# A change to a kernel

A Trainium2 kernel in raw Bass. Each change is traced through the code before it is run; then its result is given, and at the end why.

## The inputs

The reference program's inputs, by name, type and shape:

~~~text
x: float32 [8, 112, 512]
ctx_2048: float32 [8, 375, 512]
mask_Bx1xSxS2_ff0: float32 [8, 1, 112, 375]
L0_xattn_ln1_scale: float32 [512]
L0_xattn_ln1_offset: float32 [512]
L0_xattn_wq1: float32 [512, 2048]
L0_xattn_bq1: float32 [2048]
L0_xattn_wk1: float32 [512, 2048]
L0_xattn_bk1: float32 [2048]
L0_xattn_wv1: float32 [512, 2048]
L0_xattn_bv1: float32 [2048]
L0_xattn_wo1: float32 [2048, 512]
L0_xattn_bo1: float32 [512]
L0_xattn_bias_k1: float32 [1, 1, 16, 128]
L0_xattn_bias_v1: float32 [1, 1, 16, 128]
L0_xattn_ln2_scale: float32 [512]
L0_xattn_ln2_offset: float32 [512]
L0_xattn_wq2: float32 [512, 2048]
L0_xattn_bq2: float32 [2048]
L0_xattn_wk2: float32 [512, 2048]
L0_xattn_bk2: float32 [2048]
L0_xattn_wv2: float32 [512, 2048]
L0_xattn_bv2: float32 [2048]
L0_xattn_wo2: float32 [2048, 512]
L0_xattn_bo2: float32 [512]
L0_xattn_bias_k2: float32 [1, 1, 16, 128]
L0_xattn_bias_v2: float32 [1, 1, 16, 128]
L0_xattn_ln_mlp_scale: float32 [512]
L0_xattn_ln_mlp_offset: float32 [512]
L0_xattn_w_fc1: float32 [512, 2048]
L0_xattn_b_fc1: float32 [2048]
L0_xattn_w_fc2: float32 [2048, 512]
L0_xattn_b_fc2: float32 [512]
L1_xattn_Wq: float32 [512, 512]
L1_xattn_bq: float32 [512]
L1_xattn_Wk: float32 [512, 128]
L1_xattn_bk: float32 [128]
L1_xattn_Wv: float32 [512, 128]
L1_xattn_bv: float32 [128]
L1_xattn_Wo: float32 [512, 512]
L1_xattn_bo: float32 [512]
L1_xattn_gamma: float32 [512]
L1_xattn_beta: float32 [512]
~~~

## The kernel

This version passes the check below. Parts that the changes do not touch are left out, as marked.

~~~python
from contextlib import ExitStack
import numpy as np
import concourse.bass as bass
from concourse import mybir
from concourse.alu_op_type import AluOpType as ALU
F32 = mybir.dt.float32
F32R = mybir.dt.float32r
ACT = mybir.ActivationFunctionType
AX = mybir.AxisListType
P = 128
B, S, D = 8, 112, 512
T = 375
T1 = T + 1
C = D // P
LAYERS = 2
H, HD = 16, 128
G = 4
HG = H // G
TILES = [(0, 128), (128, 128), (256, T1 - 256)]
NT = len(TILES)
# ... lines 21 to 23 left out
KV, HS = 8, 16
# ... lines 25 to 29 left out
SETS = LAYERS * G
BODIES = SETS * B
MLP_BLOCK = SETS * 4
LAST_BLOCK = MLP_BLOCK + 2 * MG
SCALE0 = float(HD) ** -0.5
SCALE1 = float(HS) ** -0.5
# ... lines 36 to 42 stand in the diff
P_FC1 = P_NORM + 3 * 2 * C
P_BK1 = P_FC1 + F // P
P_ALL = P_BK1 + 1
def build(nc, x_d, ctx_d, mask_d, w_d, wkv_d, par_d, pick_d, rows_d, wrow_d, gb_d, out_d, stop_after=None):
    st = ExitStack()
    with st:
# ... lines 49 to 56 left out
        x_sb = sb("x_sb", [S, B, D])
        hT = sb("hT", [P, C, B, S])
        w_split = sb("w_split", [P, 4, 2, 4 * D], F32R)
        w_raw = sb("w_raw", [P, 2, 4 * D])
        ctx_raw = sb("ctx_raw", [P, 2, C, T])
# ... lines 62 to 73 left out
        kbias_s = sb("kbias_s", [P, 2, H], F32R)
        v_all = sb("v_all", [P, 2 * NT * D])
        v_sb = v_all[:, :].rearrange("p (s i n) -> p s i n", s=2, i=NT)
        q_sb = sb("q_sb", [S, D])
        p_sb = sb("p_sb", [S, 2 * J, NT * P])
        kh_s = sb("kh_s", [P, 2, T1], F32R)
        pT_sb = f32(kh_s[:, :, :].rearrange("p l t -> p (l t)"))[:, 0:2 * NT * S].rearrange("p (s n) -> p s n", s=2)
        hn = v_sb[0:S, 0, 0:2, :]
        gelu = v_sb[:, 0, 0:2, 0:HB * S]
        ident = sb("ident", [P, P])
        par = sb("par", [P, P_ALL])
        wrow = sb("wrow", [P, 3, D])
        bo_bc = sb("bo_bc", [S, D])
        stats = sb("stats", [S, B, 6])
        mv = sb("mv", [S, B, 2])
# ... lines 89 to 93 left out
        wkv_raw = w_raw[:, 0, 0:2 * C * P].rearrange("p (k c n) -> p k c n", k=2, c=C)
# ... lines 95 to 101 left out
        VW = NT * KV * 2 * HS
        v_wide = v_all[:, 0:2 * VW].rearrange("p (s i k n) -> p s i k n", s=2, i=NT, k=KV)
        PT = NT * J * S
        raw = w_raw[:, :, :].rearrange("p s n -> p (s n)")
# ... lines 106 to 120 left out
        x_loaded, par_loaded, out_stored, consts = sem("x_loaded"), sem("par_loaded"), sem("out_stored"), sem("consts")
        waited = sem("waited")
        ctx_loaded = [sem("ctx_loaded0"), sem("ctx_loaded1")]
        w_loaded = [sem("w_loaded0"), sem("w_loaded1")]
        mask_loaded = [sem("mask_loaded0"), sem("mask_loaded1")]
        bo_loaded, wrow_loaded, gb_loaded, wkv_loaded = sem("bo_loaded"), sem("wrow_loaded"), sem("gb_loaded"), sem("wkv_loaded")
        pick_loaded = sem("pick_loaded")
        by_sp = {n: sem(n) for n in ("rows_loaded0", "rows_loaded1")}
        rows_loaded = list(by_sp.values())
        by_pe = {n: sem(n) for n in ("q_mm", "qt_mm", "k_mm", "s_mm", "t_mm", "pv_mm", "v_mm", "y_mm", "ht_mm",
                                     "fc1_mm", "fc2_mm", "vc_mm", "kc_mm", "s1_mm", "t1_mm", "pv1_mm",
                                     "pick_mm", "z_mm")}
# ... lines 133 to 145 stand in the diff
            for s in sems.values():
                eng.sem_inc(s, CREDIT)
        def settle(eng):
            eng.sem_inc(waited, 1)
        def w_of(kind, lo):
            return w_split[:, kind, lo, :].rearrange("p (c n) -> p c n", c=4)
        WV, WQ, WK, WO = range(4)
        W1, W2 = 0, 1
        LQ, LO = 0, 1
        block = st.enter_context(nc.Block())
        @block.sync
        def _(sp):
            def context(n, b, slot):
# ... lines 159 to 169 stand in the diff
                with sp.Fori(0, G) as g:
                    w = lay * G + g
                    sp.wait_ge(q_out, w * B + CREDIT)
                    sp.wait_ge(v_out, w * B * NT + CREDIT)
                    sp.wait_ge(v_row, w * B + CREDIT)
                    sp.dma_start(wrow[:, :, :], wrow_d[w].partition_broadcast(P)).then_inc(wrow_loaded, 16)
                    for j in range(2, 6):
                        sp.wait_ge(w_lo, 16 * w + 4 * (j - 1) + CREDIT)
                        sp.dma_start(w_raw[:, j % 2, :], w_d[4 * w + j]).then_inc(w_loaded[j % 2], 16)
                    with sp.Fori(0, B // 2 - 1) as bp:
                        for bb in range(2):
                            context(w * B + 2 * bp + bb + 2, 2 * bp + bb + 2, bb)
                    for bb in range(2):
                        context(w * B + B + bb, bb, bb)
            if stop_after == "L0":
                sp.wait_ge(y_add, BODIES + CREDIT)
                sp.dma_start(out_d.rearrange("b s d -> s b d"), x_sb[:, :, :]).then_inc(out_stored, 16)
                sp.wait_ge(out_stored, 16)
                for s in range(2):
                    sp.wait_ge(ctx_loaded[s], 16 * (BODIES // 2 + 1))
                    sp.wait_ge(w_loaded[s], 16 * (MLP_BLOCK // 2 + 1))
                return
            sp.wait_ge(bo_add, LAYERS * B + CREDIT)
            sp.dma_start(bo_bc[:, :], rows_d[LAYERS, :].partition_broadcast(S)).then_inc(bo_loaded, 16)
            with sp.Fori(0, MG) as m:
                for j in range(2):
                    sp.wait_ge(w_lo, 4 * (MLP_BLOCK + 2 * m + j + 1) + CREDIT)
                    sp.dma_start(w_raw[:, j, :], w_d[MLP_BLOCK + 2 * m + j + 2]).then_inc(w_loaded[j], 16)
            sp.wait_ge(bo_add, (LAYERS + 1) * B + CREDIT)
            sp.dma_start(bo_bc[:, :], rows_d[LAYERS + 1, :].partition_broadcast(S)).then_inc(bo_loaded, 16)
            sp.dma_start(wrow[:, :, :], wrow_d[SETS].partition_broadcast(P)).then_inc(wrow_loaded, 16)
            for s in range(2):
                sp.dma_start(mask_sb[:, s, :], mask_d[s]).then_inc(mask_loaded[s], 16)
            sp.wait_ge(w_lo, 4 * (LAST_BLOCK + 1) + CREDIT)
            sp.dma_start(wkv_raw, wkv_d).then_inc(wkv_loaded, 16)
            sp.wait_ge(hm_lo, 2 * C + CREDIT)
            sp.dma_start(pick_raw, pick_d).then_inc(pick_loaded, 16)
            def keys_of(i):
                sp.wait_ge(k1_lo, i + 1 + CREDIT)
                for k in range(KV):
                    kv = ORDER[k]
                    sp.wait_ge(kh_out, KV * i + k - 1 + CREDIT)
                    for part in range(4):
                        first = kv % 2 * 4 * HS + part * HS
                        sp.dma_start(k_rows[k % 2][first:first + HS, :], f32(kh_s[kv * HS:(kv + 1) * HS, part % 2, 1:T1])
                                     ).then_inc(rows_loaded[k % 2], 16)
            sp.wait_ge(w_lo, 4 * (LAST_BLOCK + 2) + CREDIT)
# ... lines 217 to 229 left out
            for b in range(B):
                sp.wait_ge(fin, b + 1 + CREDIT)
                sp.dma_start(out_d[b], x_sb[:, b, :]).then_inc(out_stored, 16)
            sp.wait_ge(out_stored, 16 * B)
        @block.gpsimd
        def _(pool):
# ... lines 236 to 243 left out
            def add_bias_rows(times):
                pool.wait_ge(bo_loaded, (times + 1) * 16)
                for b in range(B):
                    pool.wait_ge(hn_out, times * B + b + 1 + CREDIT)
                    pool.tensor_tensor(x_sb[:, b, :], x_sb[:, b, :], bo_bc[:, :], ALU.add).then_inc(bo_add, 1)
            def body(n, bb, g):
                pool.wait_ge(v_out, NT * n + 1 + CREDIT)
                settle(pool)
                pool.tensor_copy(v_sb[0:1, bb, 0, :], wrow[0:1, 2, :]).then_inc(v_row, 1)
                for h in range(HG):
                    pool.wait_ge(s_mm, HG * n + h - 1 + CREDIT)
                    settle(pool)
                    pool.tensor_copy(kT_s[:, h % 2, :, 0:1], f32(kbias_s[:, :, bass.ds(g * HG + h, 1)])).then_inc(k_col, 1)
            with pool.Fori(0, LAYERS) as lay:
                add_bias_rows(lay)
                pool.wait_ge(kbias, 2 * lay + 2 + CREDIT)
                settle(pool)
                with pool.Fori(0, G) as g:
                    w = lay * G + g
                    pool.wait_ge(wrow_loaded, (w + 1) * 16)
# ... lines 264 to 271 left out
            pool.wait_ge(g_lo, MG * FT * 2 + CREDIT)
            pool.memset(f32(own[:, 0:at[1]]), 0.0).then_inc(wide_zero, 1)
            pool.memset(v_all[:, 0:2 * VW], 0.0).then_inc(wide_zero, 1)
            for s in range(2 * J):
                pool.memset(p_sb[:, s, T:NT * P], 0.0).then_inc(wide_zero, 1)
            def take_x(b):
                pool.wait_ge(ht_mm, (LAYERS + 1) * B + b + CREDIT)
                settle(pool)
                pool.tensor_copy(xb_sb.unsqueeze(1), x_sb[:, bass.ds(b, 1), :]).then_inc(x_taken, 1)
                pool.tensor_tensor(x_sb[:, bass.ds(b, 1), :], x_sb[:, bass.ds(b, 1), :], bo_bc[:, :].unsqueeze(1),
                                   ALU.add).then_inc(bo_add, 1)
            pool.wait_ge(bo_loaded, (LAYERS + 2) * 16)
            pool.wait_ge(m_add, MG * B + CREDIT)
            take_x(0)
            def context_lo(i, slot):
                pool.wait_ge(ctx_hi, BODIES + i + 1 + CREDIT)
                settle(pool)
                pool.tensor_tensor(ctx_s[:, slot, 1, :, 1:T1], ctx_raw[:, slot], f32(ctx_s[:, slot, 0, :, 1:T1]),
                                   ALU.subtract).then_inc(ctx_lo, 1)
            def keys_out(i, ks, ctxs):
                for k in ks:
                    kv = ORDER[k]
                    rows = slice(kv % 2 * 4 * HS, (kv % 2 + 1) * 4 * HS)
                    if kv % 2:
                        pool.wait_ge(kh_out, KV * i + k + CREDIT)
                        pool.wait_ge(ctx_lo, BODIES + ctxs + CREDIT)
# ... lines 298 to 300 left out
                    settle(pool)
# ... lines 302 to 307 left out
            with pool.Fori(0, B // 2 - 1) as t:
# ... lines 309 to 311 left out
                    keys_out(i + 1, range(0, 4), i + 2)
                    context_lo(i + 2, bb)
                    keys_out(i + 1, range(4, KV), i + 3)
            keys_out(B - 1, range(KV), B)
# ... lines 316 to 322 stand in the diff
                    cols = slice(c * D, (c + 1) * D)
                    act.activation(w_split[:, kind, 0, cols], w_raw[:, slot, cols], ACT.Copy).then_inc(w_hi, 1)
            def split_context(n, slot, loads):
                act.wait_ge(ctx_loaded[slot], 16 * loads)
                act.wait_ge(k_mm, HG * (n - 1) + CREDIT)
                act.activation(ctx_s[:, slot, 0, :, 1:T1], ctx_raw[:, slot], ACT.Copy).then_inc(ctx_hi, 1)
            def split_h(n, b):
                act.wait_ge(q_mm, n + CREDIT)
                settle(act)
                act.activation(hb_s[:, 0], hT[:, :, b, :], ACT.Copy).then_inc(hb_hi, 1)
            def key_hi(n, h, lay, g):
                act.wait_ge(k_mm, HG * n + h + 1 + CREDIT)
                act.wait_ge(s_mm, HG * n + h - 1 + CREDIT)
                settle(act)
                act.activation(kT_s[:, h % 2, 0, 1:T1], k_ps[h % 2][:, 1:T1], ACT.Identity,
                               bias=par[:, bass.ds(lay * P_LAYER + P_BK + g * HG + h, 1)]).then_inc(k_hi, 1)
            def exps(n, h):
                act.wait_ge(max_done, HG * n + h + 1 + CREDIT)
# ... lines 341 to 343 left out
            def probs_out(n, h):
                act.wait_ge(t_mm, HG * n + h + 1 + CREDIT)
                act.wait_ge(pv_mm, HG * n + h - 1 + CREDIT)
                act.activation(pT_sb[:, h % 2, :], t_ps[:, 0:NT * S], ACT.Copy).then_inc(pt_out, 1)
            def heads_hi(n):
                act.wait_ge(pv_mm, HG * (n + 1) + CREDIT)
                act.wait_ge(y_mm, n + CREDIT)
                act.activation(oT_s[:, 0], o_ps[:, 0:HG * S].rearrange("p (h q) -> p h q", h=HG),
                               ACT.Copy).then_inc(o_hi, 1)
            def queries_hi(n, bk, scale):
# ... lines 354 to 383 stand in the diff
                    act.wait_ge(ht_mm, times * B + 2 * i + 1 + CREDIT)
                    settle(act)
                    for c in range(C):
                        cols = a_ps[:, c * S:(c + 1) * S]
                        if par_at is None:
                            act.activation(hT[:, c, 2 * i, :], cols, ACT.Copy).then_inc(ht_even, 1)
                        else:
# ... lines 391 to 417 stand in the diff
            input_out(LAYERS, P_NORM + LAYERS * 2 * C)
            act.wait_ge(ht_even, B * C // 2 * (LAYERS + 1) + CREDIT)
            act.wait_ge(ht_odd, B * C // 2 * (LAYERS + 1) + CREDIT)
            act.wait_ge(y_mm, BODIES + CREDIT)
            for c in range(C):
                for half in range(2):
# ... lines 424 to 429 stand in the diff
                        k = half * FT + f
                        cols = slice(half * HB * S, (half + 1) * HB * S)
                        act.wait_ge(fc1_mm, 2 * FT * m + k + 1 + CREDIT)
                        act.wait_ge(g_lo, 2 * FT * m + k - 1 + CREDIT)
                        settle(act)
                        act.activation(gelu[:, k % 2, :], bank[k % 4][:, 0:HB * S], ACT.Gelu,
                                       bias=par[:, bass.ds(P_FC1 + m * FT + f, 1)]).then_inc(gelu_done, 1)
                        act.wait_ge(gelu_done, 2 * FT * m + k + 1 + CREDIT)
                        act.activation(g_s[:, 0, f, cols], gelu[:, k % 2, :], ACT.Copy).then_inc(g_hi, 1)
                split_block(W1, 0, MLP_BLOCK // 2 + m + 2)
                act.wait_ge(fc2_mm, B * (m + 1) + CREDIT)
                split_block(W2, 1, MLP_BLOCK // 2 + m + 2)
# ... lines 442 to 447 left out
            def split_context1(i, slot, loads):
                act.wait_ge(ctx_loaded[slot], 16 * loads)
                act.wait_ge(kc_mm, i - 1 + CREDIT)
                act.activation(ctx_s[:, slot, 0, :, 1:T1], ctx_raw[:, slot], ACT.Copy).then_inc(ctx_hi, 1)
            def input_hi(i):
                act.wait_ge(ht_mm, (LAYERS + 1) * B + i + 1 + CREDIT)
                act.wait_ge(q_mm, BODIES + i + CREDIT)
                act.activation(hb_s[:, 0], b_ps[:, 0:C * S].rearrange("p (c q) -> p c q", c=C), ACT.Copy).then_inc(hb_hi, 1)
            def keys1_hi(i):
                act.wait_ge(kc_mm, i + 1 + CREDIT)
                act.wait_ge(kh_out, KV * i + CREDIT)
                act.activation(kh_s[:, 0, 1:T1], c_ps[:, 1:T1], ACT.Identity, bias=par[:, P_BK1:P_BK1 + 1]).then_inc(k1_hi, 1)
# ... lines 460 to 470 left out
            def probs1_out(i, slot, k, t):
                if t == 0:
                    act.wait_ge(pv1_mm, 2 * i + SLOT_FREE[k] + CREDIT)
                act.wait_ge(t1_mm, NT * (KV * i + k) + t + 1 + CREDIT)
                act.activation(pT1[slot][k][:, t, :], t1_ps[t][:, 0:J * S], ACT.Copy).then_inc(pt1_out, 1)
            def sums_wide(i, slot, last):
                act.wait_ge(z1_inv, i + 1 + CREDIT)
                act.wait_ge(qt_mm, BODIES + i + (1 if last else 2) + CREDIT)
                act.activation(rz_wide, zsum1[:, slot].unsqueeze(3).broadcast_to([S, J, KV, HS]), ACT.Copy).then_inc(z_wide, 1)
            def sums_out(i):
                act.wait_ge(z_mm, i + 1 + CREDIT)
                act.wait_ge(o_lo, BODIES + i + CREDIT)
                act.activation(on_sb[:, :], b_ps[:, 0:J * S], ACT.Copy).then_inc(z_out, 1)
            def heads1_hi(i):
                act.wait_ge(o_norm, i + 1 + CREDIT)
                act.wait_ge(y_mm, BODIES + i + CREDIT)
# ... lines 487 to 535 left out
        def _(pe):
# ... lines 537 to 545 left out
            def values(n, i, slot, w, part=None):
                first, rows = TILES[i]
                if i == 0:
                    pe.wait_ge(ctx_lo, n + 1 + CREDIT)
                    pe.wait_ge(w_lo, 16 * w + 4 + CREDIT)
                out = (a_ps, b_ps, a_ps)[i]
                if i == 2 and (part is None or 0 in part):
                    pe.wait_ge(v_out, NT * n + 1 + CREDIT)
                mm = product(out[0:rows, :], [
                    (lambda l, c=c: ctx_s[:, slot, l, c, first:first + rows], lambda l, c=c: w_of(WV, l)[:, c, :])
                    for c in range(C)], part)
                if part is None or C - 1 in part:
                    mm.then_inc(v_mm, 1)
            def queries(n, kind):
                pe.wait_ge(hb_lo, n + 1 + CREDIT)
                product(a_ps[0:S, :], [(lambda l, c=c: hb_s[:, l, c, :], lambda l, c=c: w_of(kind, l)[:, c, :])
                                       for c in range(C)]).then_inc(q_mm, 1)
            def queries_turn(n, out):
                pe.wait_ge(q_out, n + 1 + CREDIT)
# ... lines 565 to 567 left out
            def keys(n, h, slot):
                pe.wait_ge(k_lo, HG * n + h - 1 + CREDIT)
# ... lines 570 to 572 left out
            def scores(n, h):
                pe.wait_ge(qt_lo, n + 1 + CREDIT)
                pe.wait_ge(k_lo, HG * n + h + 1 + CREDIT)
# ... lines 576 to 578 left out
            def probs_turn(n, h):
                pe.wait_ge(p_norm, HG * n + h + 1 + CREDIT)
                pe.wait_ge(pt_out, HG * n + h + CREDIT)
                for t in range(NT):
                    mm = pe.transpose(t_ps[:, t * S:(t + 1) * S], p_sb[:, h % 2, t * P:(t + 1) * P], ident[0:S, 0:S])
                mm.then_inc(t_mm, 1)
            def head_out(n, h, slot):
                pe.wait_ge(pt_out, HG * n + h + 1 + CREDIT)
                if h == 0:
                    pe.wait_ge(v_out, NT * (n + 1) + CREDIT)
                    pe.wait_ge(v_row, n + 1 + CREDIT)
                    pe.wait_ge(o_lo, n + CREDIT)
                for t, (_, rows) in enumerate(TILES):
                    mm = pe.matmul(o_ps[:, h * S:(h + 1) * S], v_sb[0:rows, slot, t, h * P:(h + 1) * P],
                                   pT_sb[0:rows, h % 2, t * S:(t + 1) * S], start=(t == 0), stop=(t == NT - 1))
                mm.then_inc(pv_mm, 1)
            def project(n, kind, bk=b_ps):
# ... lines 596 to 602 stand in the diff
                queries(n, WQ)
                pe.wait_ge(w_lo, 16 * w + 12 + CREDIT)
                keys(n, 0, bb)
                pe.wait_ge(y_add, n + CREDIT)
                queries_turn(n, b_ps)
                keys(n, 1, bb)
                scores(n, 0)
                keys(n, 2, bb)
                scores(n, 1)
                probs_turn(n, 0)
                keys(n, 3, bb)
# ... lines 614 to 635 stand in the diff
                for b in range(B):
                    pe.wait_ge(hn_out, times * B + b + 1 + CREDIT)
                    if b % 2:
                        pe.wait_ge(ht_odd, C * (times * B // 2 + b // 2) + CREDIT)
                    else:
                        pe.wait_ge(ht_even, C * (times * B // 2 + b // 2) + CREDIT)
                    for c in range(C):
# ... lines 643 to 663 stand in the diff
            with pe.Fori(0, MG) as m:
                pe.wait_ge(w_lo, 4 * (MLP_BLOCK + 2 * m + 1) + CREDIT)
                for half in range(2):
                    for f in range(FT):
                        k = half * FT + f
                        cols = slice(half * HB * S, (half + 1) * HB * S)
                        if k < FT * 2:
                            pe.wait_ge(hm_lo, 2 * C + CREDIT)
# ... lines 672 to 675 left out
                pe.wait_ge(w_lo, 4 * (MLP_BLOCK + 2 * m + 2) + CREDIT)
                for b in range(B):
                    pe.wait_ge(g_lo, 2 * FT * m + (FT if b < HB else 2 * FT) + CREDIT)
                    pe.wait_ge(m_add, B * m + b - 1 + CREDIT)
                    product(bank[4 + b % 2][0:S, :], [
                        (lambda l, f=f: g_s[:, l, f, b * S:(b + 1) * S], lambda l, f=f: w_of(W2, l)[:, f, :])
                        for f in range(FT)]).then_inc(fc2_mm, 1)
            pe.wait_ge(ht_even, B * C // 2 * (LAYERS + 1) + CREDIT)
            pe.wait_ge(ht_odd, B * C // 2 * (LAYERS + 1) + CREDIT)
# ... lines 685 to 690 left out
            def keys1(i, slot):
                pe.wait_ge(y_add, BODIES + i - 1 + CREDIT)
                pe.wait_ge(ctx_lo, BODIES + i + 1 + CREDIT)
                product(c_ps[:, 0:T1], [(lambda l, c=c: wk1_s[:, l, c, :], lambda l, c=c: ctx_s[:, slot, l, c, :])
                                        for c in range(C)]).then_inc(kc_mm, 1)
            def queries1(i):
                pe.wait_ge(hb_lo, BODIES + i + 1 + CREDIT)
                product(b_ps[0:S, :], [(lambda l, c=c: hb_s[:, l, c, :], lambda l, c=c: w_of(LQ, l)[:, c, :])
                                       for c in range(C)]).then_inc(q_mm, 1)
            def values1(i, slot, loads):
                pe.wait_ge(k1_lo, i + 1 + CREDIT)
                pe.wait_ge(ctx_loaded[slot], 16 * loads)
# ... lines 703 to 708 left out
            def pick_pair(i, c):
                if c == 0:
                    pe.wait_ge(qt_lo, BODIES + i + 1 + CREDIT)
# ... lines 712 to 715 left out
                for l in range(2):
                    first = c * P + 2 * HS * (1 - l)
# ... lines 718 to 813 left out
            pe.wait_ge(w_lo, 4 * (LAST_BLOCK + 2) + 1 + CREDIT)
# ... lines 815 to 817 left out
            values1(0, 0, BODIES // 2 + 1)
            queries_turn(BODIES, b_ps)
# ... lines 820 to 828 left out
            with pe.Fori(0, B // 2 - 1) as t:
                for bb in range(2):
                    body1(2 * t + bb, bb, BODIES // 2 + t + 1 + bb, False)
            for bb in range(2):
                body1(B - 2 + bb, bb, BODIES // 2 + B // 2, bb == 1)
# ... lines 834 to 840 stand in the diff
            def split_block(kind, slot, blocks, chunks=range(4)):
                for c in chunks:
                    cols = slice(c * D, (c + 1) * D)
                    low(w_split[:, kind, 0, cols], w_split[:, kind, 1, cols], w_raw[:, slot, cols], w_hi, 4 * blocks + c + 1, w_lo)
            def split_context(n, slot):
                low(ctx_s[:, slot, 0, :, 1:T1], ctx_s[:, slot, 1, :, 1:T1], ctx_raw[:, slot], ctx_hi, n + 1, ctx_lo)
            def split_h(n, b):
                low(hb_s[:, 0], hb_s[:, 1], hT[:, :, b, :], hb_hi, n + 1, hb_lo)
            def add_out(n, b, bk=b_ps):
                dve.wait_ge(y_mm, n + 1 + CREDIT)
                dve.tensor_tensor(x_sb[:, b, :], x_sb[:, b, :], bk[0:S, :], ALU.add).then_inc(y_add, 1)
            def queries_out(n, bk=a_ps):
                dve.wait_ge(q_mm, n + 1 + CREDIT)
                dve.tensor_tensor(q_sb[:, :], bk[0:S, :], wrow[0:S, 0, :], ALU.add).then_inc(q_out, 1)
            def queries_lo(n, bk, scale):
                dve.wait_ge(qt_hi, n + 1 + CREDIT)
                dve.scalar_tensor_tensor(qT_s[:, 1], bk[:, 0:HG * S].rearrange("p (h q) -> p h q", h=HG), scale,
                                         f32(qT_s[:, 0]), ALU.mult, ALU.subtract).then_inc(qt_lo, 1)
            def value_out(n, i, slot):
                dve.wait_ge(v_mm, NT * n + i + 1 + CREDIT)
                if i == 0:
                    dve.wait_ge(pv_mm, HG * (n - 1) + CREDIT)
                rows = TILES[i][1]
                dve.tensor_tensor(v_sb[0:rows, slot, i, :], (a_ps, b_ps, a_ps)[i][0:rows, :], wrow[0:rows, 1, :],
                                  ALU.add).then_inc(v_out, 1)
            def key_lo(n, h, lay, g):
                dve.wait_ge(k_hi, HG * n + h + 1 + CREDIT)
                dve.scalar_tensor_tensor(kT_s[:, h % 2, 1, 1:T1], k_ps[h % 2][:, 1:T1],
                                         par[:, bass.ds(lay * P_LAYER + P_BK + g * HG + h, 1)],
                                         f32(kT_s[:, h % 2, 0, 1:T1]), ALU.add, ALU.subtract).then_inc(k_lo, 1)
            def row_max(n, h):
                dve.wait_ge(s_mm, HG * n + h + 1 + CREDIT)
                dve.tensor_reduce(nmax[:, 0, h:h + 1], s_ps[h % 2][0:S, 0:T1], AX.X, ALU.max, negate=True).then_inc(max_done, 1)
            def normalise(n, h):
                dve.wait_ge(exp_done, HG * n + h + 1 + CREDIT)
                dve.reciprocal(rz[:, 0, h:h + 1], zsum[:, 0, h:h + 1]).then_inc(z_inv, 1)
                dve.wait_ge(z_inv, HG * n + h + 1 + CREDIT)
                dve.tensor_scalar(p_sb[:, h % 2, 0:T1], p_sb[:, h % 2, 0:T1], rz[:, 0, h:h + 1], None,
                                  ALU.mult).then_inc(p_norm, 1)
            def heads_lo(n):
# ... lines 881 to 936 stand in the diff
                dve.wait_ge(ht_mm, times * B + b - 1 + CREDIT)
                dve.tensor_scalar(hn[:, b % 2, :], x_sb[:, b, :], mv[:, b, 0:1], rstd[:, 2, b:b + 1],
                                  ALU.subtract, ALU.mult).then_inc(hn_out, 1)
            def input_odd(times, b, par_at):
                dve.wait_ge(ht_mm, times * B + b + 1 + CREDIT)
                for c in range(C):
                    cols = b_ps[:, c * S:(c + 1) * S]
                    if par_at is None:
                        dve.tensor_copy(hT[:, c, b, :], cols).then_inc(ht_odd, 1)
# ... lines 946 to 986 stand in the diff
            input_norm(LAYERS, P_NORM + LAYERS * 2 * C)
            for c in range(C):
                for half in range(2):
# ... lines 990 to 995 stand in the diff
                    for f in range(FT):
                        k = half * FT + f
                        cols = slice(half * HB * S, (half + 1) * HB * S)
                        low(g_s[:, 0, f, cols], g_s[:, 1, f, cols], gelu[:, k % 2, :], g_hi, 2 * FT * m + k + 1, g_lo)
                for b in range(B):
                    if b == 2:
                        split_block(W1, 0, MLP_BLOCK + 2 * m + 2)
                    dve.wait_ge(fc2_mm, B * m + b + 1 + CREDIT)
                    dve.tensor_tensor(x_sb[:, b, :], x_sb[:, b, :], bank[4 + b % 2][0:S, :], ALU.add).then_inc(m_add, 1)
                split_block(W2, 1, MLP_BLOCK + 2 * m + 3)
            low(wk1_s[:, 0].rearrange("p c n -> p (c n)"), wk1_s[:, 1].rearrange("p c n -> p (c n)"),
                wkv_raw[:, 0].rearrange("p c n -> p (c n)"), w_hi, 4 * (LAST_BLOCK + 2) + 1, w_lo)
            def values1_out(i, slot):
                dve.wait_ge(vc_mm, i + 1 + CREDIT)
                dve.wait_ge(pv1_mm, 2 * i - 2 + CREDIT)
                for t in range(NT):
                    rows = P if t < NT - 1 else T - (NT - 1) * P
# ... lines 1013 to 1024 left out
            def masked(i, slot, k, js=range(J)):
                dve.wait_ge(t1_mm, NT * (KV * i + k - 1) + CREDIT)
# ... lines 1027 to 1035 left out
            def probs1_odd(i, slot, k):
                dve.wait_ge(pv1_mm, 2 * i + SLOT_FREE[k] + CREDIT)
                dve.wait_ge(t1_mm, NT * (KV * i + k) + 2 + CREDIT)
# ... lines 1039 to 1046 left out
            def heads1_lo(i):
                low(oT_s[:, 0], oT_s[:, 1], on_sb[:, :].rearrange("p (j q) -> p j q", j=J), o_hi, BODIES + i + 1, o_lo)
# ... lines 1049 to 1059 left out
            def body1(i, slot, loads, last):
                if last:
                    for k in range(2, KV):
                        if k == 7:
                            sums_inverse(i, slot)
                        step(i, slot, k, following=k + 2 < KV)
                    heads1_norm(i)
# ... lines 1067 to 1072 stand in the diff
                step(i, slot, 4, soon=lambda: queries_lo(BODIES + i + 1, b_ps, SCALE1))
                step(i, slot, 5, soon=lambda: values1_out(i + 1, 1 - slot))
                dve.wait_ge(mask_loaded[1 - slot], 16 * B // 2 if loads is None else 16 * (loads - 1 + slot))
                step(i, slot, 6)
                sums_inverse(i, slot)
                step(i, slot, 7)
# ... lines 1079 to 1084 stand in the diff
            queries_out(BODIES, b_ps)
            dve.wait_ge(wide_zero, 2 + CREDIT)
            values1_out(0, 0)
            queries_lo(BODIES, b_ps, SCALE1)
# ... lines 1089 to 1092 left out
            step(0, 0, 1)
            with dve.Fori(0, B // 2 - 1) as t:
                for bb in range(2):
                    body1(2 * t + bb, bb, t + 2, False)
# ... lines 1097 to 1103 stand in the diff
                                  ALU.subtract, ALU.mult).then_inc(m_add, 1)
                dve.wait_ge(m_add, B * MG + 2 * b + 1 + CREDIT)
                dve.tensor_tensor(x_sb[:, b, :], x_sb[:, b, :], gb[:, 0, :], ALU.mult).then_inc(m_add, 1)
                dve.wait_ge(m_add, B * MG + 2 * b + 2 + CREDIT)
                dve.tensor_tensor(x_sb[:, b, :], x_sb[:, b, :], gb[:, 1, :], ALU.add).then_inc(fin, 1)
def lay_out(a):
# ... lines 1110 to 1114 left out
    for i in range(LAYERS):
        for g in range(G):
# ... lines 1117 to 1125 left out
    par = []
# ... lines 1127 to 1140 left out
    last = np.zeros((3, D), np.float32)
    last[0] = by_j(f["L1_xattn_bq"])
# ... lines 1143 to 1160 left out
~~~

## The check

Each version is built for the chip and then run in the instruction-level simulator with its race detector on. The run must end, and the outputs must be finite and agree with the reference within bounds. A version can fail by a data race, a semaphore race, a deadlock, NaN or inf, wrong values, a read of memory that it has not written, or a refusal by the build. The simulator fills memory that was never written with NaN and refuses most reads of bytes that still belong to an earlier tile.

## Change 1, to the kernel above

~~~diff
--- before.py
+++ after.py
@@ -36,7 +36,7 @@
 EPS0, EPS1 = 1e-5, 1e-6
 CREDIT = 8
 FIRST = 0
-LN_STEPS = 2 * B + 6
+LN_STEPS = 6
 PASSES = ((0, 0), (0, 1), (1, 0))
 P_BK, P_BIASK, P_LAYER = 0, H, 2 * H
 P_NORM = LAYERS * P_LAYER
@@ -133,13 +133,13 @@
         by_act = {n: sem(n) for n in ("w_hi", "ctx_hi", "hb_hi", "qt_hi", "k_hi", "exp_done", "pt_out", "o_hi", "root",
                                       "ht_even", "hm_hi", "gelu_done", "g_hi", "k1_hi", "exp1", "pt1_out", "qh_out", "z_out", "z_wide", "pick_out")}
         by_dve = {n: sem(n) for n in ("w_lo", "ctx_lo", "hb_lo", "q_out", "qt_lo", "k_lo", "max_done", "z_inv", "p_norm",
-                                      "v_out", "o_lo", "y_add", "ln_step", "hn_out", "ht_odd", "kbias", "hm_lo", "g_lo",
+                                      "v_out", "o_lo", "y_add", "ln_step", "row_step", "hn_out", "ht_odd", "kbias", "hm_lo", "g_lo",
                                       "vc_out", "k1_lo", "rmax1", "nmax1", "z1_inv", "pt1_odd", "o_norm", "m_add", "fin")}
         by_pool = {n: sem(n) for n in ("k_col", "v_row", "bo_add", "pool_step", "wide_zero", "x_taken", "kh_out")}
         q_mm, qt_mm, k_mm, s_mm, t_mm, pv_mm, v_mm, y_mm, ht_mm, fc1_mm, fc2_mm, vc_mm, kc_mm, s1_mm, t1_mm, pv1_mm, pick_mm, z_mm = by_pe.values()
         (w_hi, ctx_hi, hb_hi, qt_hi, k_hi, exp_done, pt_out, o_hi, root, ht_even, hm_hi, gelu_done, g_hi, k1_hi, exp1,
          pt1_out, qh_out, z_out, z_wide, pick_out) = by_act.values()
-        (w_lo, ctx_lo, hb_lo, q_out, qt_lo, k_lo, max_done, z_inv, p_norm, v_out, o_lo, y_add, ln_step, hn_out, ht_odd,
+        (w_lo, ctx_lo, hb_lo, q_out, qt_lo, k_lo, max_done, z_inv, p_norm, v_out, o_lo, y_add, ln_step, row_step, hn_out, ht_odd,
          kbias, hm_lo, g_lo, vc_out, k1_lo, rmax1, nmax1, z1_inv, pt1_odd, o_norm, m_add, fin) = by_dve.values()
         k_col, v_row, bo_add, pool_step, wide_zero, x_taken, kh_out = by_pool.values()
         def credit(eng, sems):
@@ -159,11 +159,12 @@
                 sp.wait_ge(ctx_lo, n - 1 + CREDIT)
                 sp.dma_start(ctx_raw[:, slot], ctx_d[b]).then_inc(ctx_loaded[slot], 16)
             credit(sp, by_sp)
+            sp.dma_start(ctx_raw[:, 0], ctx_d[0]).then_inc(ctx_loaded[0], 16)
+            sp.dma_start(w_raw[:, 0, :], w_d[0]).then_inc(w_loaded[0], 16)
+            sp.dma_start(par[:, :], par_d).then_inc(par_loaded, 16)
             sp.dma_start(x_sb[:, :, :], x_d.rearrange("b s d -> s b d")).then_inc(x_loaded, 16)
-            sp.dma_start(par[:, :], par_d).then_inc(par_loaded, 16)
-            for s in range(2):
-                sp.dma_start(ctx_raw[:, s], ctx_d[s]).then_inc(ctx_loaded[s], 16)
-                sp.dma_start(w_raw[:, s, :], w_d[s]).then_inc(w_loaded[s], 16)
+            sp.dma_start(w_raw[:, 1, :], w_d[1]).then_inc(w_loaded[1], 16)
+            sp.dma_start(ctx_raw[:, 1], ctx_d[1]).then_inc(ctx_loaded[1], 16)
             with sp.Fori(0, LAYERS) as lay:
                 sp.wait_ge(bo_add, lay * B + CREDIT)
                 sp.dma_start(bo_bc[:, :], rows_d[lay, :].partition_broadcast(S)).then_inc(bo_loaded, 16)
@@ -316,7 +317,6 @@
         @block.scalar
         def _(act):
             credit(act, by_act)
-            act.wait_ge(par_loaded, 16)
             def split_block(kind, slot, loads, chunks=range(4)):
                 act.wait_ge(w_loaded[slot], loads * 16)
                 for c in chunks:
@@ -354,30 +354,31 @@
                 act.wait_ge(qt_mm, n + 1 + CREDIT)
                 act.activation(qT_s[:, 0], bk[:, 0:HG * S].rearrange("p (h q) -> p h q", h=HG), ACT.Copy,
                                scale=scale).then_inc(qt_hi, 1)
-            def body(n, bb, b, lay, g, w, loads, last):
+            def body(n, bb, b, lay, g, w, loads, last=False, last_group=False):
                 split_context(n + 1, 1 - bb, loads)
+                if last:
+                    act.wait_ge(v_mm, NT * (n + 1) + CREDIT)
+                    split_block(WV, 0, 2 * w + 3)
                 key_hi(n, 0, lay, g)
                 queries_hi(n, b_ps, SCALE0)
                 key_hi(n, 1, lay, g)
-                if not last:
-                    split_h(n + 1, b + 1)
+                if not last_group:
+                    split_h(n + 1, 0 if last else b + 1)
                 exps(n, 0)
                 key_hi(n, 2, lay, g)
                 exps(n, 1)
                 probs_out(n, 0)
                 key_hi(n, 3, lay, g)
-                if last:
-                    split_block(WV, 0, 2 * w + 3)
+                if last and not last_group:
+                    split_block(WQ, 1, 2 * w + 3)
                 probs_out(n, 1)
                 exps(n, 2)
                 probs_out(n, 2)
                 exps(n, 3)
                 probs_out(n, 3)
                 heads_hi(n)
-                if last:
-                    split_block(WQ, 1, 2 * w + 3)
             def norm(times):
-                act.wait_ge(ln_step, LN_STEPS * times + 2 * B + 1 + CREDIT)
+                act.wait_ge(ln_step, LN_STEPS * times + 1 + CREDIT)
                 act.activation(rstd[:, 1, :], rstd[:, 0, :], ACT.Sqrt).then_inc(root, 1)
             def input_out(times, par_at):
                 for i in range(B // 2):
@@ -391,27 +392,31 @@
                             act.activation(hT[:, c, 2 * i, :], cols, ACT.Identity,
                                            scale=par[:, bass.ds(par_at + c, 1)],
                                            bias=par[:, bass.ds(par_at + C + c, 1)]).then_inc(ht_even, 1)
+            def group(lay, g, last_group):
+                w = lay * G + g
+                split_block(WK, 0, 2 * w + 2)
+                act.wait_ge(y_mm, B * w + CREDIT)
+                split_block(WO, 1, 2 * w + 2)
+                with act.Fori(0, B // 2 - 1) as bp:
+                    t = w * (B // 2) + bp
+                    for bb in range(2):
+                        body(2 * t + bb, bb, 2 * bp + bb, lay, g, w, t + 1 + bb)
+                t = w * (B // 2) + B // 2 - 1
+                for bb in range(2):
+                    body(2 * t + bb, bb, B - 2 + bb, lay, g, w, t + 1 + bb, bb == 1, bb == 1 and last_group)
             split_context(0, 0, 1)
             split_block(WV, 0, 1)
-            split_block(WQ, 1, 1)
+            act.wait_ge(par_loaded, 16)
             with act.Fori(0, LAYERS) as lay:
                 norm(lay)
                 input_out(lay, P_NORM + lay * 2 * C)
-                with act.Fori(0, G) as g:
-                    w = lay * G + g
-                    split_block(WK, 0, 2 * w + 2)
-                    act.wait_ge(ht_even, B * C // 2 * (lay + 1) + CREDIT)
-                    act.wait_ge(ht_odd, B * C // 2 * (lay + 1) + CREDIT)
-                    split_h(w * B, 0)
-                    act.wait_ge(y_mm, B * w + CREDIT)
-                    split_block(WO, 1, 2 * w + 2)
-                    with act.Fori(0, B // 2 - 1) as bp:
-                        t = w * (B // 2) + bp
-                        for bb in range(2):
-                            body(2 * t + bb, bb, 2 * bp + bb, lay, g, w, t + 1 + bb, False)
-                    t = w * (B // 2) + B // 2 - 1
-                    for bb in range(2):
-                        body(2 * t + bb, bb, B - 2 + bb, lay, g, w, t + 1 + bb, bb == 1)
+                act.wait_ge(ht_even, B * C // 2 * (lay + 1) + CREDIT)
+                act.wait_ge(ht_odd, B * C // 2 * (lay + 1) + CREDIT)
+                split_h(lay * BODIES // 2, 0)
+                split_block(WQ, 1, 2 * G * lay + 1)
+                with act.Fori(0, G - 1) as g:
+                    group(lay, g, False)
+                group(lay, G - 1, True)
             if stop_after == "L0":
                 return
             norm(LAYERS)
@@ -424,6 +429,7 @@
                     cols = slice(half * HB * S, (half + 1) * HB * S)
                     act.activation(hm_s[:, 0, c, cols], hT[:, c, half * HB:(half + 1) * HB, :].rearrange("p b q -> p (b q)"),
                                    ACT.Copy).then_inc(hm_hi, 1)
+            split_block(W2, 1, MLP_BLOCK // 2 + 1)
             with act.Fori(0, MG) as m:
                 for half in range(2):
                     for f in range(FT):
@@ -596,7 +602,8 @@
                 pe.wait_ge(o_lo, n + 1 + CREDIT)
                 product(bk[0:S, :], [(lambda l, h=h: oT_s[:, l, h, :], lambda l, h=h: w_of(kind, l)[:, h, :])
                                        for h in range(HG)]).then_inc(y_mm, 1)
-            def body(n, bb, w, last):
+            def body(n, bb, w, last=False, last_group=False):
+                nxt = w + 1 if last else w
                 if bb == 0:
                     pe.wait_ge(w_lo, 16 * w + 8 + CREDIT)
                 pe.wait_ge(v_out, NT * (n + 1) + CREDIT)
@@ -614,22 +621,22 @@
                 head_out(n, 0, bb)
                 probs_turn(n, 1)
                 scores(n, 2)
-                if not last:
-                    values(n + 1, 0, 1 - bb, w)
+                if not last_group:
+                    values(n + 1, 0, 1 - bb, nxt)
                 head_out(n, 1, bb)
                 probs_turn(n, 2)
                 scores(n, 3)
-                if not last:
-                    values(n + 1, 1, 1 - bb, w)
+                if not last_group:
+                    values(n + 1, 1, 1 - bb, nxt)
                 head_out(n, 2, bb)
                 probs_turn(n, 3)
-                if not last:
-                    values(n + 1, 2, 1 - bb, w, range(0, 1))
+                if not last_group:
+                    values(n + 1, 2, 1 - bb, nxt, range(0, 1))
                 head_out(n, 3, bb)
-                if not last:
-                    values(n + 1, 2, 1 - bb, w, range(1, C))
+                if not last_group:
+                    values(n + 1, 2, 1 - bb, nxt, range(1, C))
                 pe.wait_ge(w_lo, 16 * w + 16 + CREDIT)
-                if not last:
+                if not last_group:
                     pe.wait_ge(v_out, NT * (n + 1) + 2 + CREDIT)
                 project(n, WO)
             def turn_input(times):
@@ -643,21 +650,25 @@
                         mm = pe.transpose((a_ps, b_ps)[b % 2][:, c * S:(c + 1) * S], hn[:, b % 2, c * P:(c + 1) * P],
                                           ident[0:S, 0:S])
                     mm.then_inc(ht_mm, 1)
+            def group(w, last_group):
+                with pe.Fori(0, B // 2 - 1) as bp:
+                    for bb in range(2):
+                        body(w * B + 2 * bp + bb, bb, w)
+                for bb in range(2):
+                    body(w * B + B - 2 + bb, bb, w, bb == 1, bb == 1 and last_group)
             with pe.Fori(0, LAYERS) as lay:
+                w = lay * G
+                values(w * B, 0, 0, w)
+                pe.wait_ge(y_add, w * B + CREDIT)
+                values(w * B, 1, 0, w)
+                values(w * B, 2, 0, w)
+                pe.wait_ge(v_out, NT * (w * B + 1) + CREDIT)
                 turn_input(lay)
-                with pe.Fori(0, G) as g:
-                    w = lay * G + g
-                    pe.wait_ge(ht_even, B * C // 2 * (lay + 1) + CREDIT)
-                    pe.wait_ge(ht_odd, B * C // 2 * (lay + 1) + CREDIT)
-                    values(w * B, 0, 0, w)
-                    pe.wait_ge(y_add, w * B + CREDIT)
-                    values(w * B, 1, 0, w)
-                    values(w * B, 2, 0, w)
-                    with pe.Fori(0, B // 2 - 1) as bp:
-                        for bb in range(2):
-                            body(w * B + 2 * bp + bb, bb, w, False)
-                    for bb in range(2):
-                        body(w * B + B - 2 + bb, bb, w, bb == 1)
+                pe.wait_ge(ht_even, B * C // 2 * (lay + 1) + CREDIT)
+                pe.wait_ge(ht_odd, B * C // 2 * (lay + 1) + CREDIT)
+                with pe.Fori(0, G - 1) as g:
+                    group(lay * G + g, False)
+                group(lay * G + G - 1, True)
             if stop_after == "L0":
                 return
             turn_input(LAYERS)
@@ -834,7 +845,6 @@
         @block.vector
         def _(dve):
             credit(dve, by_dve)
-            dve.wait_ge(par_loaded, 16)
             def low(out_hi, out_lo, full, s_hi, count, s_lo):
                 dve.wait_ge(s_hi, count + CREDIT)
                 dve.tensor_tensor(out_lo, full, f32(out_hi), ALU.subtract).then_inc(s_lo, 1)
@@ -881,56 +891,58 @@
                 dve.wait_ge(o_hi, n + 1 + CREDIT)
                 dve.tensor_tensor(oT_s[:, 1], o_ps[:, 0:HG * S].rearrange("p (h q) -> p h q", h=HG), f32(oT_s[:, 0]),
                                   ALU.subtract).then_inc(o_lo, 1)
-            def body(n, bb, b, lay, g, w, last):
+            def row_stats(calls, b):
+                dve.bn_stats(stats[:, b, :], x_sb[:, b, :]).then_inc(row_step, 1)
+                dve.wait_ge(row_step, 2 * calls + 1 + CREDIT)
+                settle(dve)
+                dve.bn_aggr(mv[:, b, :], stats[:, b, :]).then_inc(row_step, 1)
+            def body(n, bb, b, lay, g, w, last=False, last_group=False):
                 split_context(n + 1, 1 - bb)
                 queries_out(n)
+                if last:
+                    split_block(WV, 0, 4 * w + 4)
                 key_lo(n, 0, lay, g)
                 queries_lo(n, b_ps, SCALE0)
                 key_lo(n, 1, lay, g)
                 row_max(n, 0)
-                if not last:
-                    split_h(n + 1, b + 1)
+                if not last_group:
+                    split_h(n + 1, 0 if last else b + 1)
                 normalise(n, 0)
                 key_lo(n, 2, lay, g)
                 row_max(n, 1)
                 normalise(n, 1)
                 key_lo(n, 3, lay, g)
                 row_max(n, 2)
-                if last:
-                    split_block(WV, 0, 4 * w + 4)
+                if last and not last_group:
+                    split_block(WQ, 1, 4 * w + 5)
                 normalise(n, 2)
-                if not last:
+                if not last_group:
+                    if last:
+                        dve.wait_ge(wrow_loaded, 16 * (w + 2))
                     value_out(n + 1, 0, 1 - bb)
                 row_max(n, 3)
                 normalise(n, 3)
-                if not last:
+                if not last_group:
                     value_out(n + 1, 1, 1 - bb)
                 heads_lo(n)
-                if not last:
+                if not last_group:
                     value_out(n + 1, 2, 1 - bb)
-                else:
-                    split_block(WQ, 1, 4 * w + 5)
                 add_out(n, b)
-            def norm(times, eps, first_batch_wait=None):
+                row_stats(B + n, b)
+            def norm(times, eps, calls):
                 base = LN_STEPS * times
-                for b in range(B):
-                    dve.bn_stats(stats[:, b, :], x_sb[:, b, :]).then_inc(ln_step, 1)
-                for b in range(B):
-                    dve.wait_ge(ln_step, base + b + 1 + CREDIT)
-                    settle(dve)
-                    dve.bn_aggr(mv[:, b, :], stats[:, b, :]).then_inc(ln_step, 1)
-                dve.wait_ge(ln_step, base + 2 * B + CREDIT)
+                dve.wait_ge(row_step, 2 * calls + CREDIT)
                 dve.tensor_scalar(rstd[:, 0, :], mv[:, :, 1], eps, None, ALU.add).then_inc(ln_step, 1)
                 dve.wait_ge(root, times + 1 + CREDIT)
                 dve.reciprocal(rstd[:, 2, :], rstd[:, 1, :]).then_inc(ln_step, 1)
                 r, a, v = rstd[:, 2, :], rstd[:, 1, :], rstd[:, 0, :]
-                dve.wait_ge(ln_step, base + 2 * B + 2 + CREDIT)
+                dve.wait_ge(ln_step, base + 2 + CREDIT)
                 dve.tensor_tensor(a, r, r, ALU.mult).then_inc(ln_step, 1)
-                dve.wait_ge(ln_step, base + 2 * B + 3 + CREDIT)
+                dve.wait_ge(ln_step, base + 3 + CREDIT)
                 dve.tensor_tensor(a, a, v, ALU.mult).then_inc(ln_step, 1)
-                dve.wait_ge(ln_step, base + 2 * B + 4 + CREDIT)
+                dve.wait_ge(ln_step, base + 4 + CREDIT)
                 dve.tensor_scalar(a, a, -0.5, 1.5, ALU.mult, ALU.add).then_inc(ln_step, 1)
-                dve.wait_ge(ln_step, base + 2 * B + 5 + CREDIT)
+                dve.wait_ge(ln_step, base + 5 + CREDIT)
                 dve.tensor_tensor(r, r, a, ALU.mult).then_inc(ln_step, 1)
                 dve.wait_ge(ln_step, base + LN_STEPS + CREDIT)
             def normed(times, b):
@@ -946,41 +958,50 @@
                     else:
                         dve.tensor_scalar(hT[:, c, b, :], cols, par[:, bass.ds(par_at + c, 1)],
                                           par[:, bass.ds(par_at + C + c, 1)], ALU.mult, ALU.add).then_inc(ht_odd, 1)
-            def input_norm(times, par_at):
-                norm(times, EPS0)
+            def input_norm(times, par_at, between=None):
+                norm(times, EPS0, B + times * BODIES // 2)
                 for b in range(B):
+                    if between:
+                        between(b)
                     normed(times, b)
                     if b % 2 == 0 and b:
                         input_odd(times, b - 1, par_at)
                 input_odd(times, B - 1, par_at)
+            def group(lay, g, last_group):
+                w = lay * G + g
+                split_block(WK, 0, 4 * w + 2)
+                split_block(WO, 1, 4 * w + 3)
+                dve.wait_ge(bo_add, B * (lay + 1) + CREDIT)
+                settle(dve)
+                with dve.Fori(0, B // 2 - 1) as bp:
+                    for bb in range(2):
+                        body(w * B + 2 * bp + bb, bb, 2 * bp + bb, lay, g, w)
+                for bb in range(2):
+                    body(w * B + B - 2 + bb, bb, B - 2 + bb, lay, g, w, bb == 1, bb == 1 and last_group)
             split_context(0, 0)
             split_block(WV, 0, 0)
-            split_block(WQ, 1, 1)
             dve.wait_ge(x_loaded, 16)
+            for b in range(B):
+                row_stats(b, b)
+            dve.wait_ge(par_loaded, 16)
             with dve.Fori(0, LAYERS) as lay:
-                dve.wait_ge(y_add, lay * (BODIES // 2) + CREDIT)
-                input_norm(lay, P_NORM + lay * 2 * C)
+                first = lay * (BODIES // 2)
+                def values_between(b):
+                    if b == 0:
+                        dve.wait_ge(wrow_loaded, 16 * (lay * G + 1))
+                    if b < NT:
+                        value_out(first, b, 0)
+                dve.wait_ge(y_add, first + CREDIT)
+                input_norm(lay, P_NORM + lay * 2 * C, values_between)
                 dve.wait_ge(k_col, lay * (BODIES // 2) * HG + CREDIT)
                 bias_k = par[:, bass.ds(lay * P_LAYER + P_BIASK, H)]
                 dve.tensor_copy(kbias_s[:, 0, :], bias_k).then_inc(kbias, 1)
                 low(kbias_s[:, 0, :], kbias_s[:, 1, :], bias_k, kbias, 2 * lay + 1, kbias)
-                with dve.Fori(0, G) as g:
-                    w = lay * G + g
-                    split_block(WK, 0, 4 * w + 2)
-                    split_h(w * B, 0)
-                    dve.wait_ge(wrow_loaded, 16 * (w + 1))
-                    value_out(w * B, 0, 0)
-                    split_block(WO, 1, 4 * w + 3, range(0, 2))
-                    value_out(w * B, 1, 0)
-                    split_block(WO, 1, 4 * w + 3, range(2, 4))
-                    value_out(w * B, 2, 0)
-                    dve.wait_ge(bo_add, B * (lay + 1) + CREDIT)
-                    settle(dve)
-                    with dve.Fori(0, B // 2 - 1) as bp:
-                        for bb in range(2):
-                            body(w * B + 2 * bp + bb, bb, 2 * bp + bb, lay, g, w, False)
-                    for bb in range(2):
-                        body(w * B + B - 2 + bb, bb, B - 2 + bb, lay, g, w, bb == 1)
+                split_h(first, 0)
+                split_block(WQ, 1, 4 * G * lay + 1)
+                with dve.Fori(0, G - 1) as g:
+                    group(lay, g, False)
+                group(lay, G - 1, True)
             if stop_after == "L0":
                 return
             dve.wait_ge(y_add, BODIES + CREDIT)
@@ -990,6 +1011,7 @@
                     cols = slice(half * HB * S, (half + 1) * HB * S)
                     low(hm_s[:, 0, c, cols], hm_s[:, 1, c, cols],
                         hT[:, c, half * HB:(half + 1) * HB, :].rearrange("p b q -> p (b q)"), hm_hi, 2 * c + half + 1, hm_lo)
+            split_block(W2, 1, MLP_BLOCK + 1)
             dve.wait_ge(bo_add, B * (LAYERS + 1) + CREDIT)
             with dve.Fori(0, MG) as m:
                 for half in range(2):
@@ -1067,6 +1089,7 @@
                     heads1_lo(i)
                     dve.wait_ge(bo_add, B * (LAYERS + 1) + i + 1 + CREDIT)
                     add_out(BODIES + i, i, c_ps)
+                    row_stats(B + BODIES + i, i)
                     return
                 step(i, slot, 2, soon=lambda: input_lo(i + 1))
                 step(i, slot, 3, late=lambda: keys1_lo(i + 1), soon=lambda: queries_out(BODIES + i + 1, b_ps))
@@ -1079,6 +1102,7 @@
                 step(i + 1, 1 - slot, 0, late=lambda: heads1_norm(i), soon=lambda: heads1_lo(i))
                 dve.wait_ge(bo_add, B * (LAYERS + 1) + i + 1 + CREDIT)
                 step(i + 1, 1 - slot, 1, late=lambda: add_out(BODIES + i, i, c_ps))
+                row_stats(B + BODIES + i, i)
             input_lo(0)
             keys1_lo(0)
             dve.wait_ge(wrow_loaded, 16 * (SETS + 1))
@@ -1097,7 +1121,7 @@
             for bb in range(2):
                 body1(B - 2 + bb, bb, None, bb == 1)
             dve.wait_ge(y_add, BODIES + B + CREDIT)
-            norm(LAYERS + 1, EPS1)
+            norm(LAYERS + 1, EPS1, B + BODIES + B)
             dve.wait_ge(gb_loaded, 16)
             for b in range(B):
                 dve.tensor_scalar(x_sb[:, b, :], x_sb[:, b, :], mv[:, b, 0:1], rstd[:, 2, b:b + 1],
~~~

### Trace

1. The diff in order.
 - `LN_STEPS` drops from 22 to 6. New DVE semaphore `row_step`.
 - SP: initial loads reordered (`ctx_raw`, `w_raw`, `par`, `x_sb`).
 - ACT: `par_loaded` wait moved; `split_block(WV…)`/`split_block(WQ…)` and `split_h` moved across groups; new `group`; `norm` counts from `+ 1`; W2 split before the MLP loop.
 - PE: `body` runs `values(n + 1…)` across group borders; the layer's first `values` now precede `turn_input`.
 - DVE: new `row_stats` (`stats`, `mv`, `x_sb`) after each `add_out`; `norm` loses its statistics loops; `input_norm` gains `between`, running `value_out(first, b, 0)` into `v_sb` slot 0; splits moved; `body1` and the final `norm` follow.

2. `LN_STEPS`: `norm` now increments `ln_step` by add, reciprocal, two multiplies, tensor_scalar, multiply: six. Waits are base+2, +3, +4, +5, +6; ACT waits base+1. The counts agree.

3. Row-count arithmetic. `row_stats(calls, b)` increments `row_step` twice and waits 2·calls+1. Before the layers: calls 0 to 7, ending at 16. Body n uses calls 8+n, so n=0 waits 17 and n=63 waits 143. `norm` for times 0, 1, 2 waits 16, 80, 144 (calls 8, 40, 72); the final one waits 2·(8+64+8)=160. These agree with the number of earlier increments.

4. Loads. Per semaphore, the order still places block 0 in slot 0 and block 1 in slot 1. `par` is first needed by ACT and DVE after their moved `par_loaded` waits: ACT waits before `norm`, DVE before its layer loop. `x_loaded` precedes the first `row_stats`. These close.

5. Weight splits. Block order is WV0, WQ1, WK2, WO3, WV4, WQ5. At layer 1, `split_block(WQ, 1, 2 * G * lay + 1)` on ACT asks for load 9 in slot 1, which is block 17 = 4·4+1, and DVE uses 4·G·lay+1 = 17. At group w's last body ACT splits block 4w+4 after `v_mm` reaches NT·(n+1), so PE has finished with the old WV. SP issues block 4w+4 once `w_lo` reaches 16w+12, met by the WK split. No count is off.

6. Start of a layer, could it hang? PE's `values(0, 0, 0, 0)` needs `ctx_lo` 1 and `w_lo` 4, both from the initial splits. DVE `norm(0)` needs `root`, and ACT gives it after `ln_step` 1. `between(0)` waits `wrow_loaded` 16; SP's waits for w=0 are satisfied by the credits. PE's tile 2 waits for `v_out` 1, which is given at b=0; `turn_input` waits `v_out` 3, given at b=2. DVE at b=2 runs `value_out` first and only then `normed(0, 2)`, whose wait is for `ht_mm` 1. No cycle.

7. Who owns the bytes of `v_sb` slot 0 there? `hn = v_sb[0:S, 0, 0:2, :]`, so `hn[:, 0, :]` is rows 0 to 111 of slot 0 tile 0, and `hn[:, 1, :]` the same rows of tile 1. DVE at b=0 runs `value_out(first, 0, 0)`, writing `v_sb[0:128, 0, 0, :]`, then `normed(0, 0)`, writing `hn[:, 0, :]` over rows 0 to 111. The wait between is `ht_mm` at times·B+b−1 = −1 plus CREDIT, already met.
 At b=1 the same happens on tile 1. From b=2 to 7, `hn` is written again and V is never redone. Formerly the values followed the whole input turn. Body 0's `head_out(0, h, 0)` then multiplies probabilities with normalised x in rows 0 to 111 of tiles 0 and 1, apart from row 0 of tile 0, which Pool refills. The values of item 0 in each layer are wrong on every schedule. Two overlapping DVE writes also have no wait that observes the first's `v_out`.

8. Pool on those bytes: does `v_row` race with `hn`? Pool's `add_bias_rows(lay)` waits for all eight `hn_out`, then `kbias`, which DVE issues after `input_odd` of b=7 has seen `ht_mm`. Pool's copy comes after both; closed.

9. `row_stats` after `add_out`. `add_out(n, b)` ends with `dve.tensor_tensor(x_sb[:, b, :], …).then_inc(y_add, 1)`. The next DVE instruction is `dve.bn_stats(stats[:, b, :], x_sb[:, b, :])`, reading the same bytes. Is any wait between them? `row_stats` waits on `row_step` only after `bn_stats`, and nothing waits for `y_add` n+1 first.
 The Trainium skill's Vector engine page says the DRAIN does not make a same-engine read-after-write safe: a tail just written was read stale without a semaphore. The old code did order this pair: DVE waited `y_add` before `input_norm` ran `bn_stats`. That wait remains, but the reads moved ahead of it. The neighbouring `reciprocal`/`tensor_scalar` pair carries its own `z_inv` wait. So body 0 already has an unordered write and read of `x_sb[:, 0, :]`, and every later body repeats it.

10. Does the rest of `row_stats` close? `bn_aggr` waits for `row_step` of its own `bn_stats`, and `norm` waits for the last `bn_aggr` before reading `mv`. In `body1`, the last item again has `add_out` directly followed by `row_stats`; for the other items `step` lies between, and its body is left out.

11. Layer-end PSUM: PE at layer 1 writes tile 0 into `a_ps` before waiting `y_add`; `project` uses `b_ps`, and the `y_add` wait precedes tile 1 into `b_ps`. `a_ps` was last read by `queries_out` of the previous body, which PE reached past through `qt` and `q_out`. Closed.

12. Weighing. Two faults stand: step 7's overwritten V, certain in value but visible only at the output comparison, and step 9's `x_sb` write and read with nothing ordering them, present from the first body on every schedule. With the race detector on, the unordered accesses (step 7's overlapping writes or step 9's pair) should be reported while the run is still going, before outputs are compared. The forecast is a data race, with wrong values as the failure if same-engine pairs escaped the detector.

Verdict before the run: it fails with a data race (chance of passing: 3 in 100).

### Result

The version failed with a data race.

~~~text
RaceCondition: Single-core race (core 0)
WRITE(v_all) without proper synchronization with prior op WRITE(v_all) which is DVE instruction #28, but this WRITE is only synchronized with DVE instructions through #27.
Prior Instruction I-7361 : DVE TensorTensor wait:S[pv_mm]>=R[DVE_tmp_7358] out=[dt.float32@v_all_set:[[3072, 128], [1, 512]]] in=[dt.float32@bank6_set:[[512, 128], [1, 512]], dt.float32@wrow_set+512:[[1536, 128], [1, 512]]] op=AluOpType.add  update:S[v_out]++1
Current Instruction I-7367 : DVE TensorScalarPtr wait:S[ht_mm]>=R[DVE_tmp_7364] out=[dt.float32@v_all_set:[[3072, 112], [1, 512]]] in=[dt.float32@x_sb_set:[[4096, 112], [1, 512]], dt.float32@mv_set:[[16, 112], [1, 1]], dt.float32@rstd_set+16:[[24, 112], [1, 1]]] op0=AluOpType.subtract reverse0=False op1=AluOpType.mult reverse1=False apply_transpose=False is_tensor_scalar_addr=False is_scalar_tensor_tensor=False is_tensor_tensor_scan=False negate_second_output=False  update:S[hn_out]++1
~~~

## Trying a fix

Step 7 found this fault: prior I-7361 is `value_out` writing slot 0 of `v_all`, and current I-7367 is `normed` writing `hn` there after only an `ht_mm` wait. Slot 1 is idle then. Step 9's missing `y_add` waits, including those in `body1`, are mended too.

~~~diff
--- before.py
+++ after.py
@@ -79,5 +79,5 @@
         kh_s = sb("kh_s", [P, 2, T1], F32R)
         pT_sb = f32(kh_s[:, :, :].rearrange("p l t -> p (l t)"))[:, 0:2 * NT * S].rearrange("p (s n) -> p s n", s=2)
-        hn = v_sb[0:S, 0, 0:2, :]
+        hn = v_sb[0:S, 1, 0:2, :]
         gelu = v_sb[:, 0, 0:2, 0:HB * S]
         ident = sb("ident", [P, P])
@@ -929,4 +929,5 @@
                     value_out(n + 1, 2, 1 - bb)
                 add_out(n, b)
+                dve.wait_ge(y_add, n + 1 + CREDIT)
                 row_stats(B + n, b)
             def norm(times, eps, calls):
@@ -1090,4 +1091,5 @@
                     dve.wait_ge(bo_add, B * (LAYERS + 1) + i + 1 + CREDIT)
                     add_out(BODIES + i, i, c_ps)
+                    dve.wait_ge(y_add, BODIES + i + 1 + CREDIT)
                     row_stats(B + BODIES + i, i)
                     return
@@ -1103,4 +1105,5 @@
                 dve.wait_ge(bo_add, B * (LAYERS + 1) + i + 1 + CREDIT)
                 step(i + 1, 1 - slot, 1, late=lambda: add_out(BODIES + i, i, c_ps))
+                dve.wait_ge(y_add, BODIES + i + 1 + CREDIT)
                 row_stats(B + BODIES + i, i)
             input_lo(0)
~~~

Item 0 keeps its values in slot 0 while `hn` uses slot 1, whose last reader finished before `y_add` let the layer start, and whose next `value_out` follows all `ht_mm` counts. Each `bn_stats` now observes its own `add_out`. The waits follow the increments on the same engine, so they cannot block. No space is added. What remains is a hidden ordering fault in the moved splits or in left-out lines. Chance of passing: 80 in 100.

The patched version passed the check.

The run bears out that `hn`, which now aliases slot 1 of `v_sb`, no longer meets item 0's values in slot 0, and that the waits let the run end; the y_add waits had no run of their own, and the patched version was not run on a chip. The patch cures the fault and keeps the change. "Each `bn_stats` now observes its own `add_out`" is too wide: the 8 before the layers have none and follow `x_loaded`.

## Why change 1 failed

The deciding rule is that writes by two DVE instructions to the same bytes count as ordered only if the second is synchronized with the first's completion, by an explicit drain or by a wait that observes it directly or through a later increment that implies it. It comes from the message, which faults two DVE writes in program order.

Before the change PE ran `values` after `turn_input` and after the `ht_even` and `ht_odd` waits, and `value_out` waits for `v_mm`, so `hn` was dead by then. A chip would be harmed even if DVE kept program order, because `head_out` would read the overwritten rows (not run).

The trace in hindsight. The forecast was right. Step 7 decided it: it named the alias, the write order and the wait that is already met. Step 12 left open which of two pairs would be met first; the result settles it for step 7.

Step 10 is false in "`step` lies between": `add_out` is passed as `late=` into that `step`, so it runs inside the call, and what follows it there is left out. Step 11 rests on left-out bank assignments.

Step 9's unordered `add_out` and `bn_stats` was never reported, since the run stopped at the first pair. The patched version puts a `y_add` wait before each `row_stats` that follows an `add_out`; no run shows what the checker says of that pair without it. The counts of steps 2, 3 and 5 recompute.

To carry over. When work is moved earlier on an engine, check every view that aliases its output buffer: a scratch view that was safe because it was dead by then may now be live, and semaphore counts that agree do not show that it is dead.
